# A change to a kernel

A Trainium2 kernel in Tile for eight cores. Each change is traced through the code before it is run; then its result is given, and at the end why.

## The inputs

From the reference program:

~~~python
kernel_name = 'mk_conv_preact_d4_conv_nhwc256_4b056c'
~~~

The reference program's inputs, by name, type and shape, before any split over the cores:

~~~text
x: bfloat16 [16, 64, 64, 256]
L0_conv_embeddings: bfloat16 [256, 1024]
L1_conv_Wf: bfloat16 [256, 32]
L1_conv_bf: bfloat16 [32]
L1_conv_Wg: bfloat16 [256, 32]
L1_conv_bg: bfloat16 [32]
L1_conv_Wh: bfloat16 [256, 256]
L1_conv_bh: bfloat16 [256]
L2_conv_w1: bfloat16 [256]
L2_conv_b1: bfloat16 [1]
L2_conv_w2: bfloat16 [256]
L2_conv_b2: bfloat16 [1]
L2_conv_w3: bfloat16 [256]
L2_conv_b3: bfloat16 [1]
L3_conv_w_qkv: bfloat16 [256, 384]
L3_conv_w_out: bfloat16 [128, 256]
L3_conv_b_out: bfloat16 [256]
L3_conv_gamma: bfloat16 [256]
L3_conv_beta: bfloat16 [256]
~~~

## The kernel

This version passes the check below.

~~~python
from concourse import bass, mybir
from concourse.libnrt import get_dma_mask_from_physical, logical_to_physical_core_id, PhysicalAddress, TRN2_NUM_CORES_PER_NODE
from concourse.masks import make_identity, make_block_diagonal
F32 = mybir.dt.float32
BF = mybir.dt.bfloat16
U32 = mybir.dt.uint32
ALU = mybir.AluOpType
ACT = mybir.ActivationFunctionType
AX = mybir.AxisListType
NSM = 2
NG = 8
NT = 4
NK = NG * NT
T = 512
C = 256
KC = 1024
GROUPS = [list(range(8))]
def input_shard_spec():
    return {"x": (("core_a", "core_b", "hbm"), None, None, None)}
def kernel(tc, ins, outs):
    nc = tc.nc
    V, S, G, PE = nc.vector, nc.scalar, nc.gpsimd, nc.tensor
    out = outs[0]
    with (
        tc.sbuf_pool(name="const", bufs=1) as cp,
        tc.sbuf_pool(name="work", bufs=2) as wp,
        tc.psum_pool(name="pss", bufs=2) as pss,
        tc.psum_pool(name="psm", bufs=3) as psm,
        tc.psum_pool(name="psf", bufs=1) as psf,
        tc.tile_pool(name="dram", bufs=1, space=bass.MemoryType.DRAM) as dp,
    ):
        def mm(shape, dt=F32):
            return psm.tile(shape, dt, name="mm", tag="mm")
        xs = []
        for s in range(NSM):
            xs.append([cp.tile([128, NT, C], BF, name=f"x{s}_{g}") for g in range(NG)])
        for s in range(NSM):
            xin = ins["x"][s].rearrange("a b c -> (a b) c").rearrange("(g t p) c -> g p t c", p=128, t=NT)
            for g in range(NG):
                nc.sync.dma_start(out=xs[s][g][:], in_=xin[g])
        ident = cp.tile([128, 128], BF, name="ident")
        make_identity(nc, ident[:])
        identf = cp.tile([128, 128], F32, name="identf")
        make_identity(nc, identf[:])
        onesf = cp.tile([128, 128], F32, name="onesf")
        V.memset(onesf[:], 1.0)
        onesb = cp.tile([128, 128], BF, name="onesb")
        V.memset(onesb[:], 1.0)
        halff = cp.tile([128, 128], F32, name="halff")
        V.memset(halff[:], -0.5)
        mhalf = cp.tile([128, 16], F32, name="mhalf")
        V.memset(mhalf[:], -0.5)
        bd8 = cp.tile([128, 128], F32, name="bd8")
        make_block_diagonal(nc, bd8[:], 8)
        bgrp = cp.tile([128, 128], F32, name="bgrp")
        V.tensor_scalar(bgrp[:], bd8[:], 1.0 / (8 * 4096), None, ALU.mult)
        bd32 = cp.tile([128, 128], F32, name="bd32")
        make_block_diagonal(nc, bd32[:], 32)
        bd32s = bd32[:].rearrange("p (h e) -> p h e", h=4)
        emb = cp.tile([128, 2, KC], BF, name="emb")
        nc.scalar.dma_start(out=emb[:], in_=ins["L0_conv_embeddings"].rearrange("(k p) n -> p k n", p=128))
        wfg = cp.tile([128, 2, 64], BF, name="wfg")
        wh0 = wp.tile([128, 2, C], BF, name="sc", bufs=2)
        w3 = cp.tile([128, 2, 3], BF, name="w3")
        wqkv = cp.tile([128, 2, 384], BF, name="wqkv")
        wout = cp.tile([128, C], BF, name="wout")
        bfg = cp.tile([64, 1], BF, name="bfg")
        bhb = cp.tile([128, C], BF, name="bhb")
        b3 = cp.tile([128, 3], BF, name="b3")
        gam = cp.tile([128, C], BF, name="gam")
        bet = cp.tile([128, C], BF, name="bet")
        brow0 = cp.tile([1, C], BF, name="brow0")
        with nc.allow_non_contiguous_dma(reason="small weight vectors"):
            q = nc.scalar
            q.dma_start(out=wfg[:, :, 0:32], in_=ins["L1_conv_Wf"].rearrange("(k p) n -> p k n", p=128))
            q.dma_start(out=wfg[:, :, 32:64], in_=ins["L1_conv_Wg"].rearrange("(k p) n -> p k n", p=128))
            q.dma_start(out=wh0[:], in_=ins["L1_conv_Wh"].rearrange("(k p) n -> p k n", p=128))
            q.dma_start(out=wqkv[:], in_=ins["L3_conv_w_qkv"].rearrange("(k p) n -> p k n", p=128))
            q.dma_start(out=wout[:], in_=ins["L3_conv_w_out"][:, :])
            for i in range(3):
                q.dma_start(out=w3[:, :, i:i + 1], in_=ins[f"L2_conv_w{i + 1}"].rearrange("(k p o) -> p k o", p=128, o=1))
                q.dma_start(out=b3[:, i:i + 1], in_=ins[f"L2_conv_b{i + 1}"].rearrange("(o n) -> o n", o=1).to_broadcast([128, 1]))
            q.dma_start(out=bfg[0:32, :], in_=ins["L1_conv_bf"].rearrange("(n o) -> n o", o=1))
            q.dma_start(out=bfg[32:64, :], in_=ins["L1_conv_bg"].rearrange("(n o) -> n o", o=1))
            for t, n in ((bhb, "L1_conv_bh"), (gam, "L3_conv_gamma"), (bet, "L3_conv_beta")):
                q.dma_start(out=t[:], in_=ins[n].rearrange("(o n) -> o n", o=1).to_broadcast([128, C]))
            q.dma_start(out=brow0[:], in_=ins["L3_conv_b_out"].rearrange("(o n) -> o n", o=1))
        nse = cp.tile([128, KC], F32, name="nse")
        for h in range(2):
            esq = wp.tile([128, 2, 512], F32, name="sc", bufs=2)
            V.tensor_tensor(esq[:], emb[:, :, h * 512:(h + 1) * 512], emb[:, :, h * 512:(h + 1) * 512], ALU.mult)
            ps = mm([128, 512])
            for ch in range(2):
                PE.matmul(ps[:], halff[:], esq[:, ch, :], start=ch == 0, stop=ch == 1)
            V.tensor_copy(nse[:, h * 512:(h + 1) * 512], ps[:])
        tab = dp.tile([KC, C], BF, name="tab")
        tabs = wp.tile([128, 8, C], BF, name="sc", bufs=2)
        for kb in range(8):
            ps = mm([128, C], BF)
            for ch in range(2):
                PE.transpose(ps[:, ch * 128:(ch + 1) * 128], emb[:, ch, kb * 128:(kb + 1) * 128], ident[:])
            S.copy(tabs[:, kb, :], ps[:])
        nc.sync.dma_start(out=tab[:, :].rearrange("(k p) c -> p k c", p=128), in_=tabs[:])
        wh = cp.tile([128, 2, C], BF, name="wh")
        V.tensor_scalar(wh[:], wh0[:], 0.5, None, ALU.mult)
        bh = cp.tile([128, 2, C], F32, name="bh")
        for i in range(2):
            V.tensor_scalar(bh[:, i, :], bhb[:], 0.5, None, ALU.mult)
        b3f = cp.tile([128, 3], F32, name="b3f")
        V.tensor_copy(b3f[:], b3[:])
        bfgf = cp.tile([64, 1], F32, name="bfgf")
        V.tensor_copy(bfgf[:], bfg[:])
        wcat = cp.tile([128, 2 * C], BF, name="wcat")
        wtmp = wp.tile([128, C], F32, name="sc", bufs=2)
        wmean = cp.tile([128, 1], F32, name="wmean")
        V.tensor_reduce(wmean[:], wout[:], AX.X, ALU.add)
        V.tensor_scalar(wmean[:], wmean[:], -1.0 / C, None, ALU.mult)
        V.tensor_scalar(wtmp[:], wout[:], wmean[:], None, ALU.add)
        V.tensor_copy(wcat[:, 0:C], wtmp[:])
        V.tensor_tensor(wcat[:, C:], wtmp[:], gam[:], ALU.mult)
        brow = cp.tile([1, 2 * C], BF, name="brow")
        btmp = cp.tile([1, C], F32, name="btmp")
        bmean = cp.tile([1, 1], F32, name="bmean")
        V.tensor_reduce(bmean[:], brow0[:], AX.X, ALU.add)
        V.tensor_scalar(bmean[:], bmean[:], -1.0 / C, None, ALU.mult)
        V.tensor_scalar(btmp[:], brow0[:], bmean[:], 0.25, ALU.add, ALU.mult)
        V.tensor_copy(brow[:, 0:C], btmp[:])
        V.tensor_tensor(brow[:, C:], btmp[:], gam[0:1, :], ALU.mult)
        attn = []
        zcol = []
        for i in range(2):
            a = cp.tile([128, NT, 128], BF, name=f"attn{i}")
            G.memset(a[:], 0.0)
            attn.append(a)
            a = cp.tile([128, NK, 128], BF, name=f"zcol{i}")
            V.memset(a[:], 0.0)
            zcol.append(a)
        vext = []
        for i in range(2):
            a = cp.tile([128, NT, 130], BF, name=f"vext{i}")
            V.memset(a[:, :, 128:130], 1.0)
            vext.append(a)
        def copy(eng, o, i):
            if eng == "v":
                V.tensor_copy(o, i)
            else:
                S.copy(o, i)
        def new_sg():
            return wp.tile([128, NG, 4], F32, name="sg", bufs=3)
        def square(xt, eng):
            sq = wp.tile([128, NT, C], BF, name="sq", bufs=2)
            if eng == "s":
                S.activation(sq[:], xt[:], ACT.Square)
            else:
                (V if eng == "v" else G).tensor_tensor(sq[:], xt[:], xt[:], ALU.mult)
            return sq
        def sums(sg, g, xt, sq, ceng="v"):
            st = mm([128, 2, 2])
            for k, src in enumerate((xt, sq)):
                for ch in range(2):
                    for t in range(NT):
                        PE.matmul(st[:, ch, k:k + 1], src[:, t, ch * 128:(ch + 1) * 128], onesb[:, 0:1],
                                  start=t == 0, stop=t == NT - 1)
            copy(ceng, sg[:, g, :], st[:].rearrange("p b c -> p (b c)"))
        def stat(sg, g, xt, eng, lag, ceng="v"):
            sq = square(xt, eng)
            for _ in range(lag):
                yield
            sums(sg, g, xt, sq, ceng)
            yield
        def stat_fin(d, key, sg):
            gp = mm([128, 4])
            for r in range(NG):
                PE.matmul(gp[:], bgrp[:], sg[:, r, :], start=r == 0, stop=r == NG - 1)
            mv = wp.tile([128, 2, 2], F32, name="mv", bufs=4)
            V.tensor_copy(mv[:].rearrange("p a b -> p (a b)"), gp[:])
            rs = wp.tile([128, 2], F32, name="rs", bufs=4)
            nm = wp.tile([128, 2], F32, name="nm", bufs=4)
            V.tensor_tensor(rs[:], mv[:, :, 0], mv[:, :, 0], ALU.mult)
            V.tensor_tensor(rs[:], mv[:, :, 1], rs[:], ALU.subtract)
            V.tensor_scalar(rs[:], rs[:], 0.0, 1e-5, ALU.max, ALU.add)
            G.tensor_tensor(rs[:], rs[:], mhalf[:, 0:2], ALU.pow)
            yield
            V.scalar_tensor_tensor(nm[:], mv[:, :, 0], -1.0, rs[:], ALU.mult, ALU.mult)
            d[key] = (rs, nm)
            yield
        def normT(xt, rn, eng, hold=None):
            rs, nm = rn
            ps = mm([128, 2, T], BF)
            for ch in range(2):
                for t in range(NT):
                    PE.transpose(ps[:, ch, t * 128:(t + 1) * 128], xt[:, t, ch * 128:(ch + 1) * 128], ident[:])
            if hold:
                u = wp.tile([128, 2, T], BF, name="uh", bufs=20)
            else:
                u = wp.tile([128, 2, T], BF, name="uT", bufs=2)
            for ch in range(2):
                if eng[ch] == "v":
                    V.tensor_scalar(u[:, ch, :], ps[:, ch, :], rs[:, ch:ch + 1], nm[:, ch:ch + 1], ALU.mult, ALU.add)
                else:
                    S.activation(u[:, ch, :], ps[:, ch, :], ACT.Identity, bias=nm[:, ch:ch + 1], scale=rs[:, ch:ch + 1])
            return u
        def l0_chunk(d, xt, g, wide, sq_eng, u_eng):
            if g == 0:
                d["u0"] = normT(xt[0], d["rn0"], u_eng)
                yield
            u = d["u0"]
            for t in range(NT):
                sc = wp.tile([128, KC], F32, name="sc", bufs=2)
                m = wp.tile([128, 2], F32, name="m", bufs=4)
                big = pss.tile([128, 2, T], F32, name="sp", tag="sp") if wide else None
                for h in range(2):
                    ps = big[:, h, :] if wide else mm([128, 512])[:]
                    for ch in range(2):
                        PE.matmul(ps, u[:, ch, t * 128:(t + 1) * 128], emb[:, ch, h * 512:(h + 1) * 512],
                                  start=ch == 0, stop=ch == 1)
                    if not wide:
                        V.tensor_tensor_reduce(sc[:, h * 512:(h + 1) * 512], ps, nse[:, h * 512:(h + 1) * 512], 1.0,
                                               -3.0e38 if h == 0 else m[:, 0:1], ALU.add, ALU.max, accum_out=m[:, h:h + 1])
                    if h == 0:
                        if t == 2 and g < NG - 1:
                            d["u0"] = normT(xt[g + 1], d["rn0"], u_eng)
                        if t == 1 and g > 0:
                            sums(d["s1"], g - 1, xt[g - 1], d["sq1"], "s" if wide else "v")
                    yield
                if wide:
                    V.tensor_tensor_reduce(sc[:], big[:].rearrange("p a b -> p (a b)"), nse[:], 1.0, -3.0e38,
                                           ALU.add, ALU.max, accum_out=m[:, 1:2])
                ix = wp.tile([128, 8], U32, name="ix", bufs=4)
                V.max_index(ix[:], m[:, 1:2].to_broadcast([128, 8]), sc[:])
                G.indirect_dma_start(out=xt[g][:, t, :], out_offset=None, in_=tab[:, :],
                                     in_offset=bass.IndirectOffsetOnAxis(ap=ix[:, 0:1], axis=0), compute_op=ALU.add)
                if t == 0 and g > 0:
                    d["sq1"] = square(xt[g - 1], sq_eng)
                yield
            if g == NG - 1:
                sq = square(xt[g], "s" if wide else sq_eng)
                yield
                yield
                sums(d["s1"], g, xt[g], sq)
                yield
        def l1_chunk(d, xt, g, wide, u_eng, sq_eng):
            u = normT(xt[g], d["rn1"], u_eng)
            yield
            fg = wp.tile([32, 2, T], BF, name="fg", bufs=2)
            ps = mm([64, T])
            for ch in range(2):
                PE.matmul(ps[:], wfg[:, ch, :], u[:, ch, :], start=ch == 0, stop=ch == 1)
            for k in range(2):
                S.activation(fg[:, k, :], ps[32 * k:32 * k + 32, :], ACT.Identity, bias=bfgf[32 * k:32 * k + 32, :])
            if not wide:
                yield
            h = wp.tile([128, NT, C], BF, name="h", bufs=3)
            big = pss.tile([128, NT, C], F32, name="sp", tag="sp") if wide else None
            for tp in range(2):
                ps = big[:, 2 * tp:2 * tp + 2, :] if wide else mm([128, 2, C])[:]
                for t in range(2):
                    for ch in range(2):
                        PE.matmul(ps[:, t, :], u[:, ch, (2 * tp + t) * 128:(2 * tp + t + 1) * 128], wh[:, ch, :],
                                  start=ch == 0, stop=ch == 1)
                if not wide:
                    V.tensor_tensor(h[:, 2 * tp:2 * tp + 2, :], ps, bh[:], ALU.add)
                    yield
            if wide:
                V.tensor_tensor(h[:], big[:], bh[:, 0:1, :].to_broadcast([128, NT, C]), ALU.add)
                yield
            sp = mm([128, NT, 64])
            for t in range(NT):
                for r in range(2):
                    o = t * 128 + r * 64
                    PE.matmul(sp[r * 64:(r + 1) * 64, t, :], fg[:, 1, o:o + 64], fg[:, 0, o:o + 64], start=True, stop=True)
            at = attn[g % 2]
            for r in range(2):
                sl = slice(r * 64, (r + 1) * 64)
                th = wp.tile([128, NT, 64], F32, name="th", bufs=2) if r == 0 else th
                S.activation(th[sl], sp[sl, :, :], ACT.Tanh, scale=0.5)
                G.tensor_scalar(at[sl, :, sl], th[sl], 1.0, None, ALU.add)
            yield
            big = pss.tile([128, NT, C], F32, name="sp", tag="sp") if wide else None
            for tp in range(2):
                ps = big[:, 2 * tp:2 * tp + 2, :] if wide else mm([128, 2, C])[:]
                for k in range(2):
                    t = 2 * tp + k
                    PE.matmul(ps[:, k, :], at[:, t, :], h[:, t, :], start=True, stop=True)
                if not wide:
                    V.tensor_tensor(xt[g][:, 2 * tp:2 * tp + 2, :], ps, xt[g][:, 2 * tp:2 * tp + 2, :], ALU.add)
                    yield
            if wide:
                V.tensor_tensor(xt[g][:], big[:], xt[g][:], ALU.add)
                yield
            yield from stat(d["s2"], g, xt[g], sq_eng, 1 if wide else 4)
        def pr_chunk(d, xt, g, u_eng):
            u = normT(xt[g], d["rn2"], u_eng, hold="u2")
            d["u2"].append(u)
            yield
            pp = mm([128, NT, 4])
            for t in range(NT):
                for ch in range(2):
                    PE.matmul(pp[:, t, 0:3], u[:, ch, t * 128:(t + 1) * 128], w3[:, ch, :], start=ch == 0, stop=ch == 1)
            V.tensor_tensor(d["av"][:, g * NT:(g + 1) * NT, :], pp[:, :, 0:3],
                            b3f[:].unsqueeze(1).to_broadcast([128, NT, 3]), ALU.add)
            yield
        def l2_prep(d, s):
            av = d["av"]
            gm = wp.tile([128, 2], F32, name="gm")
            V.tensor_reduce(gm[:, 0:1], av[:, :, 0], AX.X, ALU.max)
            V.tensor_reduce(gm[:, 1:2], av[:, :, 0], AX.X, ALU.min)
            V.tensor_scalar(gm[:, 1:2], gm[:, 1:2], -1.0, None, ALU.mult)
            ncl = zcol[0]
            V.memset(ncl[:, :, 6:9], 1.0)
            ra = wp.tile([128, NK, 1], F32, name="ra")
            a0 = av[:, :, 0:1]
            V.tensor_copy(ncl[:, :, 0:3], a0.to_broadcast([128, NK, 3]))
            V.tensor_tensor(ra[:], a0, ncl[:, :, 0:1], ALU.subtract)
            V.tensor_copy(ncl[:, :, 3:5], ra[:].to_broadcast([128, NK, 2]))
            V.tensor_tensor(ncl[:, :, 5:6], ra[:], ncl[:, :, 3:4], ALU.subtract)
            yield
            pt = mm([2, 128])
            PE.transpose(pt[:], gm[:], identf[:])
            g4 = wp.tile([2, 1], F32, name="g4")
            V.tensor_reduce(g4[:], pt[:], AX.X, ALU.max)
            d4 = wp.tile([2, 2], F32, name="d4")
            V.tensor_scalar(d4[:], identf[0:2, 0:2], g4[:], None, ALU.mult)
            nr = wp.tile([128, NK, 128], BF, name="nr")
            d["nr"] = nr
            for h in range(4):
                pn = mm([128, 8, 128], BF)
                for j in range(8):
                    PE.transpose(pn[:, j, :], ncl[:, 8 * h + j, :], ident[:])
                copy("sv"[h % 2], nr[:, 8 * h:8 * h + 8, :], pn[:])
                yield
            pb = mm([128, 2])
            PE.matmul(pb[:], onesf[0:2, :], d4[:], start=True, stop=True)
            ex = wp.tile([128, 2], F32, name="ex")
            V.tensor_copy(ex[:], pb[:])
            tcq = wp.tile([128, NK, 2], F32, name="tcq")
            V.tensor_copy(tcq[:, :, 0], av[:, :, 1])
            pm = wp.tile([128, NK], F32, name="pm")
            V.tensor_scalar(pm[:], av[:, :, 1], ex[:, 0:1], -1.0, ALU.mult, ALU.mult)
            V.scalar_tensor_tensor(tcq[:, :, 1], av[:, :, 1], ex[:, 1:2], pm[:], ALU.mult, ALU.min)
            mcl = zcol[1]
            mc6 = mcl[:, :, 0:12].rearrange("p n (k j) -> p n k j", j=6)
            rt = wp.tile([128, NK, 2], F32, name="rt")
            V.tensor_copy(mc6[:, :, :, 0], tcq[:])
            V.tensor_tensor(rt[:], tcq[:], mc6[:, :, :, 0], ALU.subtract)
            V.tensor_copy(mc6[:, :, :, 1], rt[:])
            V.tensor_tensor(mc6[:, :, :, 2], rt[:], mc6[:, :, :, 1], ALU.subtract)
            V.tensor_copy(mcl[:, :, 3:5], mcl[:, :, 0:2])
            V.tensor_copy(mcl[:, :, 5:6], mcl[:, :, 0:1])
            xc = wp.tile([128, NK, 4], BF, name="xc")
            V.tensor_copy(xc[:, :, 0:1], av[:, :, 2:3])
            V.tensor_tensor(xc[:, :, 1:2], av[:, :, 2:3], xc[:, :, 0:1], ALU.subtract)
            V.memset(xc[:, :, 2:4], 1.0)
            d["xc"] = xc
            yield
            d["mr"] = []
            for g in range(NG):
                pq = mm([128, T], BF)
                for t in range(NT):
                    PE.transpose(pq[:, t * 128:(t + 1) * 128], mcl[:, g * NT + t, :], ident[:])
                mr = wp.tile([128, T], BF, name="mr", bufs=11)
                copy("vs"[g % 2] if s == 0 else "v", mr[:], pq[:])
                d["mr"].append(mr)
                if g == 0 or s == 1:
                    yield
            yield
        def l2_sim(d, g, i):
            sp = pss.tile([128, 2, T], F32, name="sp", tag="sp")
            j, jj = divmod(i, 2)
            for k in range(2):
                q = 2 * jj + k
                PE.matmul(sp[:, k, :], d["nr"][:, NT * j + q, :], d["mr"][g][:], start=True, stop=True)
            return sp
        def l2_exp(sp):
            e = wp.tile([128, 2, T], BF, name="e", bufs=3)
            S.activation(e[:], sp[:], ACT.Exp)
            return e
        def l2_red(d, fp, e, i):
            j, jj = divmod(i, 2)
            for k in range(2):
                q = 2 * jj + k
                for mb in range(NT):
                    first = i == 0 and k == 0 and mb == 0
                    last = i == 15 and k == 1 and mb == NT - 1
                    PE.matmul(fp[:, mb, 0:3], e[:, k, mb * 128:(mb + 1) * 128], d["xc"][:, NT * j + q, 0:3],
                              start=first, stop=last, skip_group_check=True)
        def l2_tail(d, xt, u, g, fs):
            nu = wp.tile([128, NT], F32, name="nu")
            V.tensor_tensor(nu[:], fs[:, :, 0], fs[:, :, 1], ALU.add)
            V.reciprocal(fs[:, :, 2], fs[:, :, 2])
            V.tensor_tensor(nu[:], nu[:], fs[:, :, 2], ALU.mult)
            yield
            gt = wp.tile([128, NT], F32, name="gt")
            S.activation(gt[:], nu[:], ACT.Tanh, scale=0.5)
            yield
            V.tensor_scalar(gt[:], gt[:], 0.5, 0.5, ALU.mult, ALU.add)
            for tp in range(2):
                ps = mm([128, 2, C])
                for k in range(2):
                    t = 2 * tp + k
                    for ch in range(2):
                        PE.matmul(ps[:, k, ch * 128:(ch + 1) * 128], u[:, ch, t * 128:(t + 1) * 128], ident[:],
                                  start=True, stop=True)
                for k in range(2):
                    t = 2 * tp + k
                    V.scalar_tensor_tensor(xt[:, t, :], ps[:, k, :], gt[:, t:t + 1], xt[:, t, :], ALU.mult, ALU.add)
                yield
            yield from stat(d["s3"], g, xt, "g", 6)
        def p1_chunk(d, xt, g, u_eng):
            u = normT(xt[g], d["rn3"], u_eng, hold="u3")
            d["u3"].append(u)
            G.tensor_tensor(xt[g][:], xt[g][:], bet[:].unsqueeze(1).to_broadcast([128, NT, C]), ALU.add)
            yield
            kt = mm([128, T])
            for ch in range(2):
                PE.matmul(kt[:], wqkv[:, ch, 128:256], u[:, ch, :], start=ch == 0, stop=ch == 1)
            V.tensor_reduce(d["kmx"][:, g:g + 1], kt[:], AX.X, ALU.max)
            yield
        def kfin(d):
            km = wp.tile([128, 1], BF, name="km")
            V.tensor_reduce(km[:], d["kmx"][:], AX.X, ALU.max)
            kf = wp.tile([128, 1], F32, name="kf")
            V.tensor_copy(kf[:], km[:])
            nd = wp.tile([128, 128], BF, name="nd")
            V.tensor_scalar(nd[:], ident[:], kf[:], -1.0, ALU.mult, ALU.mult)
            d["nd"] = nd
            yield
        def p2_chunk(d, g, ve_eng, qt_eng, wide):
            u, nd, acc = d["u3"][g], d["nd"], d["acc"]
            qp = mm([128, NT * 4, 32])
            for t in range(NT):
                for ch in range(2):
                    PE.matmul(qp[:, 4 * t:4 * t + 4, :], u[:, ch, t * 128:(t + 1) * 128], wqkv[:, ch, 0:128], start=ch == 0, stop=ch == 1)
            qm = wp.tile([128, NT * 4, 1], F32, name="qm")
            V.tensor_reduce(qm[:, :, 0], qp[:], AX.X, ALU.max)
            qd = wp.tile([128, NT * 4, 32], F32, name="qd")
            V.tensor_tensor(qd[:], qp[:], qm[:].to_broadcast([128, NT * 4, 32]), ALU.subtract)
            yield
            kp = mm([128, NT, 128])
            for t in range(NT):
                for ch in range(2):
                    PE.matmul(kp[:, t, :], u[:, ch, t * 128:(t + 1) * 128], wqkv[:, ch, 128:256], start=ch == 0, stop=False)
                PE.matmul(kp[:, t, :], onesb[:], nd[:], start=False, stop=True)
            qe = wp.tile([128, NT * 4, 32], BF, name="qe")
            S.activation(qe[:], qd[:], ACT.Exp)
            ke = wp.tile([128, NT, 128], BF, name="ke")
            S.activation(ke[:], kp[:], ACT.Exp)
            yield
            vp = mm([128, NT, 128])
            for t in range(NT):
                for ch in range(2):
                    PE.matmul(vp[:, t, :], u[:, ch, t * 128:(t + 1) * 128], wqkv[:, ch, 256:384], start=ch == 0, stop=ch == 1)
            ve = vext[g % 2]
            copy(ve_eng, ve[:, :, 0:128], vp[:])
            qs = wp.tile([128, NT * 4, 1], F32, name="qs")
            V.tensor_reduce(qs[:, :, 0], qe[:], AX.X, ALU.add)
            V.reciprocal(qs[:], qs[:])
            qn = wp.tile([128, NT * 4, 32], BF, name="qn")
            G.tensor_tensor(qn[:], qe[:], qs[:].to_broadcast([128, NT * 4, 32]), ALU.mult)
            yield
            cx = mm([128, 129])
            for t in range(NT):
                PE.matmul(cx[:], ke[:, t, :], ve[:, t, 0:129], start=t == 0, stop=t == NT - 1)
            if g == 0:
                V.tensor_copy(acc[:], cx[:])
            else:
                V.tensor_tensor(acc[:], cx[:], acc[:], ALU.add)
            yield
            pq = mm([128, T], BF)
            qf = qn[:].rearrange("p (t h) d -> p t (h d)", t=NT)
            for t in range(NT):
                PE.transpose(pq[:, t * 128:(t + 1) * 128], qf[:, t, :], ident[:])
            qt = wp.tile([128, T], BF, name="qt", bufs=NG)
            copy(qt_eng, qt[:], pq[:])
            d["qt"].append(qt)
            yield
        def l3_mat(d):
            acc = d["acc"]
            rk = wp.tile([128, 1], F32, name="rk")
            V.reciprocal(rk[:], acc[:, 128:129])
            c1 = wp.tile([128, 128], F32, name="c1")
            V.tensor_scalar(c1[:], acc[:, 0:128], rk[:], 32.0 ** -0.5, ALU.mult, ALU.mult)
            cb = wp.tile([128, 128], BF, name="cb")
            V.tensor_tensor(cb[:], c1[:], bd32[:], ALU.mult)
            yield
            pt = mm([128, 128], BF)
            PE.transpose(pt[:], cb[:], ident[:])
            ct = wp.tile([128, 128], BF, name="ct")
            V.tensor_copy(ct[:], pt[:])
            yield
            pm = mm([128, 2 * C])
            PE.matmul(pm[:], ct[:], wcat[:], start=True, stop=False)
            PE.matmul(pm[:], onesb[0:1, :], brow[:], start=False, stop=True)
            ms = wp.tile([128, 2 * C], BF, name="ms")
            V.tensor_copy(ms[:], pm[:])
            d["ms"] = ms
            yield
        def p3_chunk(d, xt, s, g, wide):
            qt, ms = d["qt"][g], d["ms"]
            mva = wp.tile([128, NT, 2], F32, name="mva")
            for tp in range(2):
                ps = mm([128, 2, C])
                for k in range(2):
                    t = 2 * tp + k
                    PE.matmul(ps[:, k, :], qt[:, t * 128:(t + 1) * 128], ms[:, 0:C], start=True, stop=True)
                for k in range(2):
                    t = 2 * tp + k
                    bs = wp.tile([128, 6], F32, name="bs", bufs=4)
                    V.bn_stats(bs[:], ps[:, k, :])
                    V.bn_aggr(mva[:, t, :], bs[:])
                if not wide:
                    yield
            rl = wp.tile([128, NT], F32, name="rl", bufs=3)
            V.tensor_scalar(rl[:], mva[:, :, 1], 1e-3, None, ALU.add)
            G.tensor_tensor(rl[:], rl[:], mhalf[:, 0:NT], ALU.pow)
            yield
            big = pss.tile([128, NT, C], F32, name="sp", tag="sp") if wide else None
            for tp in range(2):
                ps = big[:, 2 * tp:2 * tp + 2, :] if wide else mm([128, 2, C])[:]
                for k in range(2):
                    t = 2 * tp + k
                    PE.matmul(ps[:, k, :], qt[:, t * 128:(t + 1) * 128], ms[:, C:], start=True, stop=True)
                for k in range(2):
                    t = 2 * tp + k
                    V.scalar_tensor_tensor(xt[g][:, t, :], ps[:, k, :], rl[:, t:t + 1], xt[g][:, t, :], ALU.mult, ALU.add)
                if not wide:
                    yield
            yield
            send(s, g, xt[g][:].rearrange("p t c -> p (t c)"))
            yield
        def send(s, g, ot):
            st = [wp.tile([128, NT * C], BF, name="uh", bufs=20) for _ in range(7)]
            with tc.collective(replica_groups=GROUPS, shared_outs=[t[:] for t in st], sems=1, stream="o", alternate_barrier_sems=True) as cc:
                (recv,) = cc.sems
                for arm in tc.SwitchCoreId([mybir.EngineType.Pool]):
                    r = arm.logical % 8
                    first = (arm.logical - r) % TRN2_NUM_CORES_PER_NODE
                    phys = [logical_to_physical_core_id(first + i, arm.node_id_4, trn_type="TRN2") for i in range(8)]
                    pa = PhysicalAddress.from_phys(phys[0])
                    if r != 0:
                        cc.remote_dma(st[r - 1][:], ot, remote_sem=recv, pid=pa.pnc, routing_id=arm.pa.rid,
                                      dma_engine_mask=get_dma_mask_from_physical(phys[r], phys[0]))
                    else:
                        inc = sum(bin(get_dma_mask_from_physical(p, phys[0])).count("1") for p in phys[1:])
                        cc.wait_entry_barrier(synchronizes=[t[:] for t in st])
                        cc.wait_inc(recv, inc, acquire=[t[:] for t in st])
            with tc.If(nc.sync.partition_id() == 0):
                for r in range(8):
                    dst = out[NSM * r + s].rearrange("a b c -> (a b) c").rearrange("(g t p) c -> g p t c", p=128, t=NT)[g]
                    src = ot if r == 0 else st[r - 1][:]
                    nc.sync.dma_start(out=dst, in_=src.rearrange("p (t c) -> p t c", c=C))
        def stagger(gens, lag):
            gens = list(gens)
            live, nxt, wait = [], 0, 0
            while live or nxt < len(gens):
                if nxt < len(gens) and wait <= 0:
                    live.append(gens[nxt])
                    nxt += 1
                    wait = lag
                wait -= 1
                for x in list(live):
                    try:
                        next(x)
                    except StopIteration:
                        live.remove(x)
                yield
        def front(s, d, fast):
            xt = xs[s]
            d["s1"], d["s2"] = new_sg(), new_sg()
            d["u2"] = []
            d["av"] = wp.tile([128, NK, 3], F32, name="av")
            for g in range(NG):
                yield from l0_chunk(d, xt, g, fast, "g", "ss" if fast else "vv")
            yield from stat_fin(d, "rn1", d["s1"])
            yield from stagger([l1_chunk(d, xt, g, fast, "ss", "s" if fast else "g") for g in range(NG)], 1 if fast else 5)
            yield from stat_fin(d, "rn2", d["s2"])
            yield from stagger([pr_chunk(d, xt, g, "vs") for g in range(NG)], 1)
            yield from l2_prep(d, s)
        def s0(s, d, eng):
            sg = new_sg()
            yield from stagger([stat(sg, g, xs[s][g], eng[g % len(eng)], 1) for g in range(NG)], 1)
            yield from stat_fin(d, "rn0", sg)
        def mid(s, d):
            d["s3"] = new_sg()
            sims, es, tails = {}, {}, []
            total = NG * 16
            fp = None
            for i in range(total + 2):
                if i == 0:
                    sims[0] = l2_sim(d, 0, 0)
                if i + 1 < total:
                    sims[i + 1] = l2_sim(d, *divmod(i + 1, 16))
                if i < total:
                    es[i] = l2_exp(sims.pop(i))
                k = i - 1
                if 0 <= k < total:
                    g, n = divmod(k, 16)
                    if n == 0:
                        fp = psf.tile([128, NT, 4], F32, name="fp", tag="fp")
                    l2_red(d, fp, es.pop(k), n)
                    if n == 15:
                        fs = wp.tile([128, NT, 3], F32, name="fs")
                        V.tensor_copy(fs[:], fp[:, :, 0:3])
                        tails.append(l2_tail(d, xs[s][g], d["u2"][g], g, fs))
                for x in list(tails):
                    try:
                        next(x)
                    except StopIteration:
                        tails.remove(x)
                yield
            while tails:
                for x in list(tails):
                    try:
                        next(x)
                    except StopIteration:
                        tails.remove(x)
                yield
            yield from stat_fin(d, "rn3", d["s3"])
        def back(s, d, wide):
            xt = xs[s]
            d["u3"], d["qt"] = [], []
            d["kmx"] = wp.tile([128, NG], F32, name="kmx")
            d["acc"] = wp.tile([128, 129], F32, name="acc")
            yield from stagger([p1_chunk(d, xt, g, "ss" if wide else "vv") for g in range(NG)], 1)
            yield from kfin(d)
            e = "s" if wide else "v"
            yield from stagger([p2_chunk(d, g, e, e, wide) for g in range(NG)], 2 if wide else 3)
            yield from l3_mat(d)
            yield from stagger([p3_chunk(d, xt, s, g, wide) for g in range(NG)], 1 if wide else 4)
        def run(gen):
            for _ in gen:
                pass
        def weave(main, n_main, fill, n_fill):
            a = b = 0
            fill_live = True
            for _ in main:
                a += 1
                while fill_live and b * n_main < a * n_fill:
                    try:
                        next(fill)
                        b += 1
                    except StopIteration:
                        fill_live = False
            run(fill)
            print("weave", a, b)
        ET = mybir.EngineType
        with tc.manual_schedule(engines={ET.PE, ET.Activation, ET.DVE, ET.Pool}):
            da, db = {}, {}
            run(s0(0, da, "vs"))
            side = s0(1, db, "g")
            for n, _ in enumerate(front(0, da, True)):
                if n > 100:
                    next(side, None)
            run(side)
            weave(mid(0, da), 140, front(1, db, False), 130)
            weave(mid(1, db), 140, back(0, da, False), 75)
            run(back(1, db, True))
~~~

## The check

Each version is built for the chip and then run in the instruction-level simulator with its race detector on. The run must end, and the outputs must be finite and agree with the reference within bounds. A version can fail by a data race, a semaphore race, a deadlock, NaN or inf, wrong values, a read of memory that it has not written, or a refusal by the build. The simulator fills memory that was never written with NaN and refuses most reads of bytes that still belong to an earlier tile. Tile gives a tile its slot at its first write; tiles of one tag take their slots in the order in which the code first writes them, while other ready work may be reordered; a deadlock over slots is found when the kernel is built.

## Change 1, to the kernel above

~~~diff
--- before.py
+++ after.py
@@ -14,6 +14,7 @@
 T = 512
 C = 256
 KC = 1024
+WARM = 48
 GROUPS = [list(range(8))]
 def input_shard_spec():
     return {"x": (("core_a", "core_b", "hbm"), None, None, None)}
@@ -40,12 +41,37 @@
                 nc.sync.dma_start(out=xs[s][g][:], in_=xin[g])
         ident = cp.tile([128, 128], BF, name="ident")
         make_identity(nc, ident[:])
+        onesb = cp.tile([128, 128], BF, name="onesb")
+        V.memset(onesb[:], 1.0)
+        def copy(eng, o, i):
+            if eng == "v":
+                V.tensor_copy(o, i)
+            else:
+                S.copy(o, i)
+        def new_sg():
+            return wp.tile([128, NG, 4], F32, name="sg", bufs=3)
+        def square(xt, eng):
+            sq = wp.tile([128, NT, C], BF, name="sq", bufs=2)
+            if eng == "s":
+                S.activation(sq[:], xt[:], ACT.Square)
+            else:
+                (V if eng == "v" else G).tensor_tensor(sq[:], xt[:], xt[:], ALU.mult)
+            return sq
+        def sums(sg, g, xt, sq, ceng="v"):
+            st = mm([128, 2, 2, WARM])
+            for k, src in enumerate((xt, sq)):
+                for ch in range(2):
+                    for t in range(NT):
+                        PE.matmul(st[:, ch, k, :], src[:, t, ch * 128:(ch + 1) * 128], onesb[:, 0:WARM],
+                                  start=t == 0, stop=t == NT - 1)
+            copy(ceng, sg[:, g, :], st[:, :, :, 0:1].rearrange("p b c o -> p (b c o)"))
+        sg0 = new_sg()
+        for g in range(NG):
+            sums(sg0, g, xs[0][g], square(xs[0][g], "vs"[g % 2]))
         identf = cp.tile([128, 128], F32, name="identf")
         make_identity(nc, identf[:])
         onesf = cp.tile([128, 128], F32, name="onesf")
         V.memset(onesf[:], 1.0)
-        onesb = cp.tile([128, 128], BF, name="onesb")
-        V.memset(onesb[:], 1.0)
         halff = cp.tile([128, 128], F32, name="halff")
         V.memset(halff[:], -0.5)
         mhalf = cp.tile([128, 16], F32, name="mhalf")
@@ -60,7 +86,7 @@
         emb = cp.tile([128, 2, KC], BF, name="emb")
         nc.scalar.dma_start(out=emb[:], in_=ins["L0_conv_embeddings"].rearrange("(k p) n -> p k n", p=128))
         wfg = cp.tile([128, 2, 64], BF, name="wfg")
-        wh0 = wp.tile([128, 2, C], BF, name="sc", bufs=2)
+        wh0 = wp.tile([128, 2, C], BF, name="sc", bufs=3)
         w3 = cp.tile([128, 2, 3], BF, name="w3")
         wqkv = cp.tile([128, 2, 384], BF, name="wqkv")
         wout = cp.tile([128, C], BF, name="wout")
@@ -87,14 +113,14 @@
             q.dma_start(out=brow0[:], in_=ins["L3_conv_b_out"].rearrange("(o n) -> o n", o=1))
         nse = cp.tile([128, KC], F32, name="nse")
         for h in range(2):
-            esq = wp.tile([128, 2, 512], F32, name="sc", bufs=2)
+            esq = wp.tile([128, 2, 512], F32, name="sc", bufs=3)
             V.tensor_tensor(esq[:], emb[:, :, h * 512:(h + 1) * 512], emb[:, :, h * 512:(h + 1) * 512], ALU.mult)
             ps = mm([128, 512])
             for ch in range(2):
                 PE.matmul(ps[:], halff[:], esq[:, ch, :], start=ch == 0, stop=ch == 1)
             V.tensor_copy(nse[:, h * 512:(h + 1) * 512], ps[:])
         tab = dp.tile([KC, C], BF, name="tab")
-        tabs = wp.tile([128, 8, C], BF, name="sc", bufs=2)
+        tabs = wp.tile([128, 8, C], BF, name="sc", bufs=3)
         for kb in range(8):
             ps = mm([128, C], BF)
             for ch in range(2):
@@ -111,7 +137,7 @@
         bfgf = cp.tile([64, 1], F32, name="bfgf")
         V.tensor_copy(bfgf[:], bfg[:])
         wcat = cp.tile([128, 2 * C], BF, name="wcat")
-        wtmp = wp.tile([128, C], F32, name="sc", bufs=2)
+        wtmp = wp.tile([128, C], F32, name="sc", bufs=3)
         wmean = cp.tile([128, 1], F32, name="wmean")
         V.tensor_reduce(wmean[:], wout[:], AX.X, ALU.add)
         V.tensor_scalar(wmean[:], wmean[:], -1.0 / C, None, ALU.mult)
@@ -133,35 +159,13 @@
             G.memset(a[:], 0.0)
             attn.append(a)
             a = cp.tile([128, NK, 128], BF, name=f"zcol{i}")
-            V.memset(a[:], 0.0)
+            G.memset(a[:], 0.0)
             zcol.append(a)
         vext = []
         for i in range(2):
             a = cp.tile([128, NT, 130], BF, name=f"vext{i}")
             V.memset(a[:, :, 128:130], 1.0)
             vext.append(a)
-        def copy(eng, o, i):
-            if eng == "v":
-                V.tensor_copy(o, i)
-            else:
-                S.copy(o, i)
-        def new_sg():
-            return wp.tile([128, NG, 4], F32, name="sg", bufs=3)
-        def square(xt, eng):
-            sq = wp.tile([128, NT, C], BF, name="sq", bufs=2)
-            if eng == "s":
-                S.activation(sq[:], xt[:], ACT.Square)
-            else:
-                (V if eng == "v" else G).tensor_tensor(sq[:], xt[:], xt[:], ALU.mult)
-            return sq
-        def sums(sg, g, xt, sq, ceng="v"):
-            st = mm([128, 2, 2])
-            for k, src in enumerate((xt, sq)):
-                for ch in range(2):
-                    for t in range(NT):
-                        PE.matmul(st[:, ch, k:k + 1], src[:, t, ch * 128:(ch + 1) * 128], onesb[:, 0:1],
-                                  start=t == 0, stop=t == NT - 1)
-            copy(ceng, sg[:, g, :], st[:].rearrange("p b c -> p (b c)"))
         def stat(sg, g, xt, eng, lag, ceng="v"):
             sq = square(xt, eng)
             for _ in range(lag):
@@ -170,8 +174,9 @@
             yield
         def stat_fin(d, key, sg):
             gp = mm([128, 4])
-            for r in range(NG):
-                PE.matmul(gp[:], bgrp[:], sg[:, r, :], start=r == 0, stop=r == NG - 1)
+            sf = wp.tile([128, 4], F32, name="sf")
+            V.tensor_reduce(sf[:], sg[:].rearrange("p g k -> p k g"), AX.X, ALU.add)
+            PE.matmul(gp[:], bgrp[:], sf[:], start=True, stop=True)
             mv = wp.tile([128, 2, 2], F32, name="mv", bufs=4)
             V.tensor_copy(mv[:].rearrange("p a b -> p (a b)"), gp[:])
             rs = wp.tile([128, 2], F32, name="rs", bufs=4)
@@ -200,13 +205,20 @@
                 else:
                     S.activation(u[:, ch, :], ps[:, ch, :], ACT.Identity, bias=nm[:, ch:ch + 1], scale=rs[:, ch:ch + 1])
             return u
+        def l0_index(d):
+            if "pend" in d:
+                xt, t, m, sc = d.pop("pend")
+                ix = wp.tile([128, 8], U32, name="ix", bufs=4)
+                V.max_index(ix[:], m[:, 1:2].to_broadcast([128, 8]), sc[:])
+                G.indirect_dma_start(out=xt[:, t, :], out_offset=None, in_=tab[:, :],
+                                     in_offset=bass.IndirectOffsetOnAxis(ap=ix[:, 0:1], axis=0), compute_op=ALU.add)
         def l0_chunk(d, xt, g, wide, sq_eng, u_eng):
             if g == 0:
                 d["u0"] = normT(xt[0], d["rn0"], u_eng)
                 yield
             u = d["u0"]
             for t in range(NT):
-                sc = wp.tile([128, KC], F32, name="sc", bufs=2)
+                sc = wp.tile([128, KC], F32, name="sc", bufs=3)
                 m = wp.tile([128, 2], F32, name="m", bufs=4)
                 big = pss.tile([128, 2, T], F32, name="sp", tag="sp") if wide else None
                 for h in range(2):
@@ -218,22 +230,23 @@
                         V.tensor_tensor_reduce(sc[:, h * 512:(h + 1) * 512], ps, nse[:, h * 512:(h + 1) * 512], 1.0,
                                                -3.0e38 if h == 0 else m[:, 0:1], ALU.add, ALU.max, accum_out=m[:, h:h + 1])
                     if h == 0:
-                        if t == 2 and g < NG - 1:
+                        if t == 1 and g < NG - 1:
                             d["u0"] = normT(xt[g + 1], d["rn0"], u_eng)
-                        if t == 1 and g > 0:
+                        if t == 3 and g > 0:
                             sums(d["s1"], g - 1, xt[g - 1], d["sq1"], "s" if wide else "v")
                     yield
                 if wide:
                     V.tensor_tensor_reduce(sc[:], big[:].rearrange("p a b -> p (a b)"), nse[:], 1.0, -3.0e38,
                                            ALU.add, ALU.max, accum_out=m[:, 1:2])
-                ix = wp.tile([128, 8], U32, name="ix", bufs=4)
-                V.max_index(ix[:], m[:, 1:2].to_broadcast([128, 8]), sc[:])
-                G.indirect_dma_start(out=xt[g][:, t, :], out_offset=None, in_=tab[:, :],
-                                     in_offset=bass.IndirectOffsetOnAxis(ap=ix[:, 0:1], axis=0), compute_op=ALU.add)
-                if t == 0 and g > 0:
+                l0_index(d)
+                d["pend"] = (xt[g], t, m, sc)
+                if t == 2 and g > 0:
                     d["sq1"] = square(xt[g - 1], sq_eng)
                 yield
             if g == NG - 1:
+                l0_index(d)
+                yield
+                yield
                 sq = square(xt[g], "s" if wide else sq_eng)
                 yield
                 yield
@@ -347,11 +360,13 @@
             V.tensor_tensor(mc6[:, :, :, 2], rt[:], mc6[:, :, :, 1], ALU.subtract)
             V.tensor_copy(mcl[:, :, 3:5], mcl[:, :, 0:2])
             V.tensor_copy(mcl[:, :, 5:6], mcl[:, :, 0:1])
-            xc = wp.tile([128, NK, 4], BF, name="xc")
+            xcf = wp.tile([128, NK * 4 + WARM], BF, name="xc")
+            xc = xcf[:, 0:NK * 4].rearrange("p (n k) -> p n k", k=4)
+            V.memset(xcf[:, NK * 4:], 0.0)
             V.tensor_copy(xc[:, :, 0:1], av[:, :, 2:3])
             V.tensor_tensor(xc[:, :, 1:2], av[:, :, 2:3], xc[:, :, 0:1], ALU.subtract)
             V.memset(xc[:, :, 2:4], 1.0)
-            d["xc"] = xc
+            d["xc"] = xcf
             yield
             d["mr"] = []
             for g in range(NG):
@@ -382,7 +397,7 @@
                 for mb in range(NT):
                     first = i == 0 and k == 0 and mb == 0
                     last = i == 15 and k == 1 and mb == NT - 1
-                    PE.matmul(fp[:, mb, 0:3], e[:, k, mb * 128:(mb + 1) * 128], d["xc"][:, NT * j + q, 0:3],
+                    PE.matmul(fp[:, mb, :], e[:, k, mb * 128:(mb + 1) * 128], d["xc"][:, 4 * (NT * j + q):4 * (NT * j + q) + WARM],
                               start=first, stop=last, skip_group_check=True)
         def l2_tail(d, xt, u, g, fs):
             nu = wp.tile([128, NT], F32, name="nu")
@@ -495,7 +510,7 @@
             V.tensor_copy(ms[:], pm[:])
             d["ms"] = ms
             yield
-        def p3_chunk(d, xt, s, g, wide):
+        def p3_var(d, g, wide):
             qt, ms = d["qt"][g], d["ms"]
             mva = wp.tile([128, NT, 2], F32, name="mva")
             for tp in range(2):
@@ -508,12 +523,14 @@
                     bs = wp.tile([128, 6], F32, name="bs", bufs=4)
                     V.bn_stats(bs[:], ps[:, k, :])
                     V.bn_aggr(mva[:, t, :], bs[:])
-                if not wide:
-                    yield
-            rl = wp.tile([128, NT], F32, name="rl", bufs=3)
+                yield
+            rl = wp.tile([128, NT], F32, name="rl", bufs=NG + 1)
             V.tensor_scalar(rl[:], mva[:, :, 1], 1e-3, None, ALU.add)
             G.tensor_tensor(rl[:], rl[:], mhalf[:, 0:NT], ALU.pow)
-            yield
+            d["rl"].append(rl)
+            yield
+        def p3_out(d, xt, s, g, wide):
+            qt, ms, rl = d["qt"][g], d["ms"], d["rl"][g]
             big = pss.tile([128, NT, C], F32, name="sp", tag="sp") if wide else None
             for tp in range(2):
                 ps = big[:, 2 * tp:2 * tp + 2, :] if wide else mm([128, 2, C])[:]
@@ -522,7 +539,12 @@
                     PE.matmul(ps[:, k, :], qt[:, t * 128:(t + 1) * 128], ms[:, C:], start=True, stop=True)
                 for k in range(2):
                     t = 2 * tp + k
-                    V.scalar_tensor_tensor(xt[g][:, t, :], ps[:, k, :], rl[:, t:t + 1], xt[g][:, t, :], ALU.mult, ALU.add)
+                    if wide and k == 0:
+                        y = wp.tile([128, C], BF, name="y", bufs=3)
+                        S.activation(y[:], ps[:, k, :], ACT.Copy, scale=rl[:, t:t + 1])
+                        V.tensor_tensor(xt[g][:, t, :], y[:], xt[g][:, t, :], ALU.add)
+                    else:
+                        V.scalar_tensor_tensor(xt[g][:, t, :], ps[:, k, :], rl[:, t:t + 1], xt[g][:, t, :], ALU.mult, ALU.add)
                 if not wide:
                     yield
             yield
@@ -558,7 +580,7 @@
                     nxt += 1
                     wait = lag
                 wait -= 1
-                for x in list(live):
+                for x in live[::-1]:
                     try:
                         next(x)
                     except StopIteration:
@@ -596,7 +618,7 @@
                 if 0 <= k < total:
                     g, n = divmod(k, 16)
                     if n == 0:
-                        fp = psf.tile([128, NT, 4], F32, name="fp", tag="fp")
+                        fp = psf.tile([128, NT, WARM], F32, name="fp", tag="fp")
                     l2_red(d, fp, es.pop(k), n)
                     if n == 15:
                         fs = wp.tile([128, NT, 3], F32, name="fs")
@@ -621,12 +643,14 @@
             d["u3"], d["qt"] = [], []
             d["kmx"] = wp.tile([128, NG], F32, name="kmx")
             d["acc"] = wp.tile([128, 129], F32, name="acc")
-            yield from stagger([p1_chunk(d, xt, g, "ss" if wide else "vv") for g in range(NG)], 1)
+            yield from stagger([p1_chunk(d, xt, g, "vs" if wide else "vv") for g in range(NG)], 1)
             yield from kfin(d)
             e = "s" if wide else "v"
             yield from stagger([p2_chunk(d, g, e, e, wide) for g in range(NG)], 2 if wide else 3)
             yield from l3_mat(d)
-            yield from stagger([p3_chunk(d, xt, s, g, wide) for g in range(NG)], 1 if wide else 4)
+            d["rl"] = []
+            yield from stagger([p3_var(d, g, wide) for g in range(NG)], 1 if wide else 3)
+            yield from stagger([p3_out(d, xt, s, g, wide) for g in range(NG)], 1 if wide else 4)
         def run(gen):
             for _ in gen:
                 pass
@@ -646,10 +670,10 @@
         ET = mybir.EngineType
         with tc.manual_schedule(engines={ET.PE, ET.Activation, ET.DVE, ET.Pool}):
             da, db = {}, {}
-            run(s0(0, da, "vs"))
+            run(stat_fin(da, "rn0", sg0))
             side = s0(1, db, "g")
             for n, _ in enumerate(front(0, da, True)):
-                if n > 100:
+                if n > 104:
                     next(side, None)
             run(side)
             weave(mid(0, da), 140, front(1, db, False), 130)
~~~

### Trace

1. The diff, hunk by hunk.
 - `WARM = 48` is new. `onesb`, `copy`, `new_sg`, `square` and `sums` move up; `st` becomes `[128, 2, 2, WARM]` in tag "mm"; `sg0` is filled during setup.
 - Tag "sc" goes from 2 to 3 buffers.
 - `zcol` memsets move from V to G.
 - `stat_fin` reduces `sg` into `sf` and runs one matmul.
 - `l0_index` delays max_index and the gather by one tile; `normT`, `square` and `sums` move within `l0_chunk`.
 - `xc` becomes `xcf` of 176 columns; `fp` becomes `[128, NT, WARM]`.
 - `p3_chunk` splits into `p3_var` and `p3_out`; `rl` has 9 buffers; tag "y" is new; the yield between tile pairs becomes unconditional.
 - `stagger` walks `live[::-1]`.
 - `back` and the driver follow: engines "vs", lag 3, `n > 104`.

2. `sums`. `st` takes 2·2·48·4 = 768 bytes, inside one 2 KiB bank. Each group of four matmuls closes before the next opens, so a later `start` clears no open group. Column 0 of each 48 equals the old single column, and the copy takes `st[:, :, :, 0:1]` in order b, c. `onesb` is memset under that name before the first `sums`. `xs[0][g]` is filled by the DMA above, which Tile tracks. This closes.

3. `stat_fin`. `sg` is viewed as `p k g` and summed over g into `[128, 4]`, then multiplied by `bgrp`. The sum over eight matmuls equals one matmul of the sum, by linearity. All eight `sg` rows are written, by the setup loop or by `sums(..., g, ...)`. Tag "sg" has 3 buffers: sg0, s1 of sample 0 and the side tile, then s2 of sample 0, which reuses sg0 after `stat_fin` has read it. The values hold.

4. `l0_index`. Is any gather still missing when `square(xt[g-1])` runs? Tile 3 of g-1 is pended and gathered at t=0 of g; the square comes at t=2 and the sums at t=3. The last chunk calls `l0_index(d)` before its square. Two "sc" tiles are alive at once against three buffers. `normT(xt[g+1])` at t=1 takes the second "uT" slot while local `u` still serves t=2 and 3. Yields are 1 + 96 + 5 + 2 = 104, so `n > 104` starts the side work in L1. No gap is left.

5. `xcf` and `fp`. The last window is 4·31 = 124 to 172, inside 176; columns 128 to 175 are memset to 0. `fp` is 4·48·4 = 768 bytes. Only the first matmul carries `start`; the other three mb ranges find cleared bits and overwrite, as the Trainium skill's PSUM page describes for disjoint columns in one bank. The readers take `fp[:, :, 0:3]`, which are the original three products. Closed.

6. Space. The growth is 4096 (sc) + 1536 (y) + 192 (rl) + 192 (xc) + 64 (sf) = 6080 bytes per partition. With 32-byte padding, const adds up as x 32768, masks 3648, weights and rows from emb to brow0 8544, nse to bmean 10368, attn 2048, zcol 16384, vext 2112: 75872. Work:
 - sc 12288, sg 384, sq 4096, sf/mv/rs/nm 448, uh 40960, uT 4096, m/ix 256, fg 4096, h 6144, th 2048: 74816.
 - av to d4 1216, nr 16384, ex to rt 1344, xc 704, mr 11264, e 6144: 37056, running 111872.
 - fs to nd 2048, qm to qn 10496, qt 8192, rk to ms 4160, mva/bs/rl/y 2016: running 138784.
 The total is 214656, against 208576 before. The Trainium skill's SBUF page gives 224 minus 16, about 208 KiB (212992), so the count is 1664 over that nominal figure. The kernel's actual allocator limit is not printed and the page's number is approximate. A build refusal for space therefore stays a serious possibility.

7. `stagger` reversed, L1 wide, lag 1. Chunk steps: 0 normT; 1 fg and h; 2 attention; 3 add; 4 square; 5 sums. The newest chunk runs first.
 - "uT": step 0 of g+1 writes before step 1 of g reads; two alive, two buffers.
 - "h": written at step 1, read at step 3; three alive, three buffers.
 - `attn[g % 2]`: g+1 writes the other tile.
 - "sq": can B's square block A's `sums`? B's square is on Activation, while A's `sums` is on PE with its copy on DVE. With the side stream holding the second slot, Activation waits for PE, and PE needs only A's finished square. The side's squares are on Pool and likewise wait for PE. No cycle arises.

8. `stagger` reversed, `p3_var` wide, lag 1. The chunk now has steps: 0 (tile pair 0), 1 (tile pair 1), 2 (`rl`). The lines are `mva = wp.tile([128, NT, 2], F32, name="mva")`, `V.bn_aggr(mva[:, t, :], bs[:])`, then `yield` after each pair, and finally `V.tensor_scalar(rl[:], mva[:, :, 1], 1e-3, None, ALU.add)`. `wp` has `bufs=2` and "mva" names no other count, so there are two slots. How many are alive in the third tick?
 - Tick 0: chunk 0 step 0 first-writes mva0 (slot 0).
 - Tick 1: live is [0, 1]; reversed, chunk 1 first-writes mva1 (slot 1), then chunk 0 does its second pair.
 - Tick 2: live is [0, 1, 2]; reversed, chunk 2 step 0 comes first and its `bn_aggr` first-writes mva2. Both slots are held. Chunk 1's second pair follows, and only then does chunk 0 read mva0 for `rl`.

9. Does another engine free the slot, as in step 7? The last reader of mva0 is `V.tensor_scalar`, on DVE; the blocked writer of mva2 is `V.bn_aggr`, also on DVE. `with tc.manual_schedule(engines={ET.PE, ET.Activation, ET.DVE, ET.Pool})` names DVE, so its instructions keep the written order. The `bn_aggr` waits for a release that depends on an instruction behind it in the same queue. Walking `live` forward would have put chunk 0's read first; the reversal together with the new unconditional yield makes the cycle. The old wide path wrote all of `mva` in one step and read it in that same step.

10. The same stagger elsewhere. Non-wide `p3_var` has lag 3: chunk g reads at tick 3g+2, before g+1 writes at 3g+3, so only one is alive. `back(0, da, False)` passes; `back(1, db, True)` is the wide one that meets the cycle. `p2_chunk` wide has lag 2, with "qd" written at step 0 and read at step 1. `rl` has 9 buffers for 8 chunks, and `d["rl"]` is appended in g order. "y" is written by Activation and read next by V, three buffers.

11. Weighing. The "mva" cycle does not depend on timing: three tiles alive over two slots, writer and releaser on one fixed queue. Slot deadlocks are found at build. The space total is the rival, resting on an approximate limit. No value error or unwritten read was found. The forecast is a deadlock over "mva" in the wide `p3_var`.

Verdict before the run: it deadlocks (chance of passing: 6 in 100).

### Result

The version was refused by the build.

~~~text
ValueError: Not enough space for pool "work" with 135.53125 kb per partition, max_allocated=0 in MemoryType.SB. There was 133.75 kb per partition left
Pool allocated at kernel.py:27
~~~

## Trying a fix

Step 6 counted 138784 bytes for "work", the message's 135.53125 kb; 133.75 kb remain, so 1824 bytes are missing. The third "sc" buffer costs 4096 and is unneeded: DVE alone writes and reads the two live tiles. Steps 8 and 9's hidden "mva" cycle needs a third slot.

~~~diff
--- before.py
+++ after.py
@@ -87,5 +87,5 @@
         nc.scalar.dma_start(out=emb[:], in_=ins["L0_conv_embeddings"].rearrange("(k p) n -> p k n", p=128))
         wfg = cp.tile([128, 2, 64], BF, name="wfg")
-        wh0 = wp.tile([128, 2, C], BF, name="sc", bufs=3)
+        wh0 = wp.tile([128, 2, C], BF, name="sc", bufs=2)
         w3 = cp.tile([128, 2, 3], BF, name="w3")
         wqkv = cp.tile([128, 2, 384], BF, name="wqkv")
@@ -114,5 +114,5 @@
         nse = cp.tile([128, KC], F32, name="nse")
         for h in range(2):
-            esq = wp.tile([128, 2, 512], F32, name="sc", bufs=3)
+            esq = wp.tile([128, 2, 512], F32, name="sc", bufs=2)
             V.tensor_tensor(esq[:], emb[:, :, h * 512:(h + 1) * 512], emb[:, :, h * 512:(h + 1) * 512], ALU.mult)
             ps = mm([128, 512])
@@ -121,5 +121,5 @@
             V.tensor_copy(nse[:, h * 512:(h + 1) * 512], ps[:])
         tab = dp.tile([KC, C], BF, name="tab")
-        tabs = wp.tile([128, 8, C], BF, name="sc", bufs=3)
+        tabs = wp.tile([128, 8, C], BF, name="sc", bufs=2)
         for kb in range(8):
             ps = mm([128, C], BF)
@@ -138,5 +138,5 @@
         V.tensor_copy(bfgf[:], bfg[:])
         wcat = cp.tile([128, 2 * C], BF, name="wcat")
-        wtmp = wp.tile([128, C], F32, name="sc", bufs=3)
+        wtmp = wp.tile([128, C], F32, name="sc", bufs=2)
         wmean = cp.tile([128, 1], F32, name="wmean")
         V.tensor_reduce(wmean[:], wout[:], AX.X, ALU.add)
@@ -219,5 +219,5 @@
             u = d["u0"]
             for t in range(NT):
-                sc = wp.tile([128, KC], F32, name="sc", bufs=3)
+                sc = wp.tile([128, KC], F32, name="sc", bufs=2)
                 m = wp.tile([128, 2], F32, name="m", bufs=4)
                 big = pss.tile([128, 2, T], F32, name="sp", tag="sp") if wide else None
@@ -513,5 +513,5 @@
         def p3_var(d, g, wide):
             qt, ms = d["qt"][g], d["ms"]
-            mva = wp.tile([128, NT, 2], F32, name="mva")
+            mva = wp.tile([128, NT, 2], F32, name="mva", bufs=3)
             for tp in range(2):
                 ps = mm([128, 2, C])
~~~

"work" becomes 138784 - 4096 + 32 = 134720 bytes, or 131.5625 kb, under 133.75. With two "sc" slots, max_index of tile t precedes the first write of tile t+2 on DVE, so no cycle forms. Three "mva" slots hold chunks 0, 1 and 2 until `rl` is computed. The setup tiles had two "sc" slots before the change. The remaining risk is another fault that the refusal hid; a pass is likely. Chance of passing: 80 in 100.

The patched version passed the check.

The pass confirms that "work" fits and that two "sc" and three "mva" slots serve together; the patched version was not run on a chip. The patch cures the shortage for the check. It gives up the third "sc" buffer, which the change had set on five lines, while the delayed gather stays. "DVE alone" holds for the tiles in `l0_chunk`; the setup tiles also use DMA, PE and Activation. The "mva" hunk was not tested alone.

## Why change 1 failed

A pool's padded slots, each tag's largest tile times its `bufs`, must fit in what the pools before it leave of each partition. The build applies this rule, and the Trainium skill's SBUF page puts the usable size at about 208 KiB. Before the change "work" took 132704 bytes, which left 4256 spare, and the added 6080 went past that. The "mva" slots come under a second rule: a first write that waits for a slot must not stand ahead of the read that frees it on one ordered queue. The old wide path wrote and read `mva` within one step.

On a chip. The build refuses this version, so no program exists and nothing reaches a chip.

The trace in hindsight. Step 11 went wrong in its ranking. It called the space total a "rival, resting on an approximate limit" and put the slot cycle first. Step 6 had already counted the work pool exactly and put the total 1664 over 212992, while the old total of 208576 lay under it. The printed figures therefore pointed to the refusal that came. The message leaves 136960 bytes, where 212992 less the trace's const sum leaves 137120. The printed code does not explain that 160-byte difference, which only worsens the shortage.

Step 4 had also noted two "sc" tiles alive against three buffers, so the slack that the patched version takes back was in view.

Steps 8 and 9 remain likely, but their cycle was never run. The space refusal came first, and the patched version, with `name="mva", bufs=3`, does not have it.

To carry over. When a change adds buffers and tags to a nearly full SBUF pool, add up the padded slots. If the sum passes the usable size, weigh that refusal ahead of a slot deadlock, even when the excess is under 2 KiB.
